# A change to a kernel

A Trainium2 kernel in Tile for eight cores. Each change is traced through the code before it is run; then its result is given, and at the end why.

## The inputs

From the reference program:

~~~python
kernel_name = 'mk_seq_postln_d1_jaxref_r8_ce12b5'
_drawn_inputs = setup_float32
def setup_float32(seed: int=0):
    np.random.seed(seed)
    _w = jnp.asarray
    def _L0_attn_setup():
        import jax, jax.numpy as jnp
        import numpy as np
        LN_EPS = 1e-05
        DENOM_EPS = 1e-06
        NUM_HEADS = 16
        def _layer_norm(x, gamma, beta):
            mu = jnp.mean(x, axis=-1, keepdims=True)
            var = jnp.mean(jnp.square(x - mu), axis=-1, keepdims=True)
            return (x - mu) * jax.lax.rsqrt(var + LN_EPS) * gamma + beta
        key = jax.random.key(0)
        k1, k2, k3 = jax.random.split(key, 3)
        B, L, D = (4, 512, 128)
        x = jax.random.normal(k1, (B, L, D), dtype=jnp.float32)
        gamma = jnp.ones((D,), dtype=jnp.float32)
        beta = jnp.zeros((D,), dtype=jnp.float32)
        Wqkv = jax.random.normal(k2, (D, 3 * D), dtype=jnp.float32) / np.sqrt(D)
        Wout = jax.random.normal(k3, (D, D), dtype=jnp.float32) / np.sqrt(D)
        return {'x': x, 'gamma': gamma, 'beta': beta, 'Wqkv': Wqkv, 'Wout': Wout}
    _L0_attn_in = _L0_attn_setup()
    def _L0_ffn_setup():
        import jax, jax.numpy as jnp
        import numpy as np
        B, S, D, E, F = (2, 256, 128, 14, 256)
        key = jax.random.key(0)
        k = jax.random.split(key, 4)
        h = jax.random.normal(k[0], (B, S, D), dtype=jnp.float32)
        router_w = jax.random.normal(k[1], (D, E), dtype=jnp.float32) * 0.02
        w1 = jax.random.uniform(k[2], (E, D, F), dtype=jnp.float32, minval=-1.0, maxval=1.0) * float(np.sqrt(6.0 / D))
        w2 = jax.random.uniform(k[3], (E, F, D), dtype=jnp.float32, minval=-1.0, maxval=1.0) * float(np.sqrt(6.0 / F))
        b1 = jnp.zeros((E, F), dtype=jnp.float32)
        b2 = jnp.zeros((E, D), dtype=jnp.float32)
        return {'h': h, 'router_w': router_w, 'w1': w1, 'b1': b1, 'w2': w2, 'b2': b2}
    _L0_ffn_in = _L0_ffn_setup()
    _d = {'L0_attn_x': _L0_attn_in['x'], 'L0_attn_gamma': _L0_attn_in['gamma'], 'L0_attn_beta': _L0_attn_in['beta'], 'L0_attn_Wqkv': _L0_attn_in['Wqkv'], 'L0_attn_Wout': _L0_attn_in['Wout'], 'L0_ffn_router_w': _L0_ffn_in['router_w'], 'L0_ffn_w1': _L0_ffn_in['w1'], 'L0_ffn_b1': _L0_ffn_in['b1'], 'L0_ffn_w2': _L0_ffn_in['w2'], 'L0_ffn_b2': _L0_ffn_in['b2']}
    _x0 = _d['L0_attn_x']
    _d['L0_attn_x'] = jax.random.normal(jax.random.fold_in(jax.random.key(0), 1), (2, 1024, 128), dtype=_x0.dtype)
    del _x0
    return _d
def setup_float32(seed=0):
    import zlib
    import numpy as np
    out = dict(_drawn_inputs(seed))
    spreads = {'L0_attn_gamma': (1.0, 0.6),
     'L0_attn_beta': (0.0, 0.1),
     'L0_ffn_b1': (0.0, 0.784),
     'L0_ffn_b2': (0.0, 0.769)}
    factors = {}
    for name, (base, spread) in spreads.items():
        noise = np.random.default_rng([zlib.crc32(name.encode()), seed]).standard_normal(out[name].shape)
        drawn = base * np.exp(spread * noise) if base else spread * noise
        out[name] = jnp.asarray(drawn.astype(out[name].dtype))
    for name, factor in factors.items():
        out[name] = (out[name] * factor).astype(out[name].dtype)
    return out
def setup_inputs():
    return {k: jnp.asarray(v).astype(jnp.bfloat16) for k, v in setup_float32(0).items()}
~~~

## The kernel

This version passes the check below.

~~~python
import numpy as np
from contextlib import ExitStack
from concourse import mybir, bass
from concourse.libnrt import logical_to_physical_core_id, get_dma_mask_from_physical, PhysicalAddress
ACT = mybir.ActivationFunctionType
ALU = mybir.AluOpType
X = mybir.AxisListType.X
bf = mybir.dt.bfloat16
f32 = mybir.dt.float32
E, F, D, H, HD = 14, 256, 128, 16, 8
L = D - 1
W = (11, 1, 1, 0, 0, 1, 0, 8, 2)
def input_shard_spec():
    return {"L0_attn_x": ("core_a", ("core_b", "hbm"), None)}
def kernel(tc, ins, outs):
    nc = tc.nc
    x = ins["L0_attn_x"][:, :, :]
    gamma = ins["L0_attn_gamma"][:]
    beta = ins["L0_attn_beta"][:]
    wqkv = ins["L0_attn_Wqkv"][:, :]
    wout = ins["L0_attn_Wout"][:, :]
    wr = ins["L0_ffn_router_w"][:, :]
    w1 = ins["L0_ffn_w1"][:, :, :]
    b1 = ins["L0_ffn_b1"][:, :]
    w2 = ins["L0_ffn_w2"][:, :, :]
    b2 = ins["L0_ffn_b2"][:, :]
    out = outs[0][:, :, :]
    stack = ExitStack()
    G = [list(range(8))]
    V, S, T, GP = nc.vector, nc.scalar, nc.tensor, nc.gpsimd
    with (
        tc.sbuf_pool(name="sb", bufs=1) as P,
        tc.sbuf_pool(name="hidp", bufs=12) as HP,
        tc.psum_pool(name="ps", bufs=1) as PS,
        tc.manual_schedule(),
    ):
        def sb(shape, dt, name):
            return P.tile(shape, dt, name=name)
        def bank(b, name, n=128, dt=f32):
            return PS.tile([128, n], dt, name=name, offset=2048 * b)
        xb = sb([128, 2, D], bf, "xb")
        wq_s = sb([128, 3 * D], bf, "wq_s")
        wg = sb([128, 3 * D], bf, "wg")
        gam = sb([128, 1], bf, "gam")
        bet = sb([128, 1], bf, "bet")
        wo_s = sb([128, D], bf, "wo_s")
        w1raw = sb([128, E, F], bf, "w1raw")
        w1p = sb([128, E, F], bf, "w1p")
        w2s = sb([128, E, 2, D], bf, "w2s")
        wr_s = sb([128, E], bf, "wr_s")
        b2_s = sb([128, D], bf, "b2_s")
        GP.memset(b2_s[:], 0.0)
        nc.sync.dma_start(out=xb[:, 0, :], in_=x[0, 0:128, :])
        nc.sync.dma_start(out=xb[:, 1, :], in_=x[0, 128:256, :])
        nc.sync.dma_start(out=wq_s[:], in_=wqkv)
        nc.sync.dma_start(out=gam[:], in_=gamma.unsqueeze(1), allow_slow_non_contiguous=True)
        nc.sync.dma_start(out=bet[:], in_=beta.unsqueeze(1), allow_slow_non_contiguous=True)
        S.preload_act_table_set("natural_log_exp_and_others")
        def load_w1(a, b):
            nc.sync.dma_start(out=w1raw[:, a:b, :], in_=w1[a:b].rearrange("e d f -> d e f"))
        load_w1(0, 4)
        load_w1(4, 8)
        nc.sync.dma_start(out=wo_s[:], in_=wout)
        nc.sync.dma_start(out=wr_s[:], in_=wr)
        load_w1(8, E)
        nc.sync.dma_start(out=w1p[L:D, :, :], in_=b1.unsqueeze(0))
        nc.sync.dma_start(out=b2_s[0:E, :], in_=b2)
        ident = sb([128, 128], bf, "ident")
        GP.memset(ident[:], 0.0)
        GP.affine_select(out=ident[:], in_=ident[:], compare_op=ALU.not_equal, fill=1.0, base=0,
                         pattern=[[-1, 128]], channel_multiplier=1)
        m16 = sb([128, H], f32, "m16")
        GP.memset(m16[:], 1.0)
        GP.affine_select(out=m16[:], in_=m16[:], compare_op=ALU.is_ge, fill=0.0, base=0,
                         pattern=[[-HD, H]], channel_multiplier=1)
        GP.affine_select(out=m16[:], in_=m16[:], compare_op=ALU.is_ge, fill=0.0, base=HD - 1,
                         pattern=[[HD, H]], channel_multiplier=-1)
        cm = sb([128, 128], bf, "cm")
        GP.affine_select(out=cm[:], in_=ident[:], compare_op=ALU.not_equal, fill=-1.0, base=-L,
                         pattern=[[0, 128]], channel_multiplier=1)
        GP.affine_select(out=cm[:], in_=cm[:], compare_op=ALU.not_equal, fill=0.0, base=-2 * L,
                         pattern=[[1, 128]], channel_multiplier=1)
        dmy = sb([128, 256], bf, "dmy")
        V.memset(dmy[:], 0.0)
        pd = bank(5, "pd", 256)
        def warm(n):
            for _ in range(n):
                T.matmul(pd[:], lhsT=dmy[:, 0:128], rhs=dmy[:], start=True, stop=True)
        ones = sb([1, 256], bf, "ones")
        V.memset(ones[:], 1.0)
        neg1 = sb([128, 1], f32, "neg1")
        V.memset(neg1[:], -1.0)
        epsln = sb([128, 1], f32, "epsln")
        V.memset(epsln[:], 1e-5)
        epsd = sb([128, 128], bf, "epsd")
        GP.memset(epsd[:], 0.0)
        left = np.float32(1e-6)
        for r in range(3):
            part = np.float32(np.asarray([left]).view(np.uint32)[0:1].__and__(np.uint32(0xFFFF0000)).view(np.float32)[0])
            GP.memset(epsd[32 * r:32 * r + 1, :], float(part))
            left = np.float32(left - part)
        onesd = sb([128, 256], bf, "onesd")
        GP.memset(onesd[:], 1.0)
        va = [sb([128, H, HD + 1], bf, f"va{j}") for j in range(2)]
        yT = [sb([128, 128], bf, f"yT{j}") for j in range(2)]
        for j in range(2):
            V.memset(va[j][:, :, HD:HD + 1], 1.0)
            V.memset(yT[j][96:128, :], 1.0)
        ident2 = sb([128, 128], bf, "ident2")
        V.tensor_scalar(out=ident2[:], in0=ident[:], scalar1=2.0, scalar2=None, op0=ALU.mult)
        vpid = V.partition_id()
        spid = nc.sync.partition_id()
        GP.tensor_tensor(out=wg[:], in0=wq_s[:], in1=gam[:].to_broadcast([128, 3 * D]), op=ALU.mult)
        pT = [bank(6 + j, f"pT{j}", 128, bf) for j in range(2)]
        pv = [bank(j, f"pv{j}") for j in range(2)]
        pk = [bank(2 + j, f"pk{j}") for j in range(2)]
        pq = bank(4, "pq", 256)
        T.matmul(pq[:], lhsT=ones[:, 0:128], rhs=ones[:], start=True, stop=False)
        warm(W[0])
        st1 = sb([128, 2, 6], f32, "st1")
        mv1 = sb([128, 2, 2], f32, "mv1")
        rs1 = sb([128, 2], f32, "rs1")
        xc = [sb([128, D], bf, f"xc{j}") for j in range(2)]
        for j in range(2):
            V.bn_stats(out=st1[:, j, :], in_=xb[:, j, :])
            V.bn_aggr(out=mv1[:, j, :], in_=st1[:, j, :])
            S.activation(out=rs1[:, j:j + 1], in_=mv1[:, j, 1:2], func=ACT.Ln, bias=epsln[:])
            S.activation(out=rs1[:, j:j + 1], in_=rs1[:, j:j + 1], func=ACT.Exp, scale=-0.5)
        for j in range(2):
            V.tensor_scalar(out=xc[j][:], in0=xb[:, j, :], scalar1=mv1[:, j, 0:1], scalar2=None, op0=ALU.subtract)
        zed = sb([128, 1024], bf, "zed")
        gat = [nc.dram_tensor(f"gat{j}", [8, 128, 128], bf) for j in range(2)]
        pio = sb([128, 1], f32, "pio")
        nmh = sb([128, 2], bf, "nmh")
        nml = sb([128, 2], bf, "nml")
        nmd = sb([128, 2], f32, "nmd")
        woc = sb([128, D], bf, "woc")
        stw = sb([128, 6], f32, "stw")
        mvw = sb([128, 2], f32, "mvw")
        xh = [sb([128, D], bf, f"xh{j}") for j in range(2)]
        xnT = [sb([128, 128], bf, f"xnT{j}") for j in range(2)]
        def beta_mm(j, kv):
            p, c = (pk, D) if kv == "k" else (pv, 2 * D)
            T.matmul(p[j][:], lhsT=bet[:].to_broadcast([128, 128]), rhs=wq_s[:, c:c + D], start=True, stop=False)
        for j in range(2):
            V.tensor_scalar(out=xh[j][:], in0=xc[j][:], scalar1=rs1[:, j:j + 1], scalar2=None, op0=ALU.mult)
            T.transpose(pT[j][:], xh[j][:], ident[:])
            if j == 0:
                beta_mm(0, "k")
                beta_mm(0, "v")
        beta_mm(1, "k")
        for j in range(2):
            V.tensor_copy(xnT[j][:], pT[j][:])
        for j in range(2):
            T.matmul(pk[j][:], lhsT=xnT[j][:], rhs=wg[:, D:2 * D], start=False, stop=True)
            T.matmul(pv[j][:], lhsT=xnT[j][:], rhs=wg[:, 2 * D:3 * D], start=False, stop=True)
            if j == 0:
                beta_mm(1, "v")
        T.matmul(pq[:], lhsT=wq_s[:, 0:D], rhs=bet[:].to_broadcast([128, 256]), start=False, stop=False)
        for j in range(2):
            T.matmul(pq[:, j * 128:(j + 1) * 128], lhsT=wg[:, 0:D], rhs=xnT[j][:], start=False, stop=(j == 1))
        pws = {}
        def center(h, b):
            pws[h] = bank(b, f"pw{h}", 512)
            T.matmul(pws[h][:], lhsT=cm[:], rhs=w1raw[:, 2 * h:2 * h + 2, :].rearrange("p e f -> p (e f)"), start=True, stop=True)
        def center_out(eng, h):
            o, i = w1p[0:L, 2 * h:2 * h + 2, :], pws[h][0:L, :].rearrange("p (e f) -> p e f", e=2)
            if eng is S:
                S.activation(out=o, in_=i, func=ACT.Copy)
            else:
                V.tensor_copy(o, i)
        ek = [sb([128, D], bf, f"ek{j}") for j in range(2)]
        ks = [sb([128, D], bf, f"ks{j}") for j in range(2)]
        def vh(j):
            return pv[j][:].rearrange("p (h e) -> p h e", h=H)
        rk = [sb([128, D], bf, f"rk{j}") for j in range(2)]
        for j in range(2):
            S.activation(out=ek[j][:], in_=pk[j][:], func=ACT.Exp)
        V.tensor_scalar(out=rk[0][:], in0=pk[0][:], scalar1=0.0, scalar2=None, op0=ALU.max)
        S.activation(out=va[1][:, :, 0:HD], in_=vh(1), func=ACT.Copy)
        V.tensor_copy(va[0][:, :, 0:HD], vh(0))
        V.tensor_scalar(out=rk[1][:], in0=pk[1][:], scalar1=0.0, scalar2=None, op0=ALU.max)
        for j in range(2):
            V.tensor_scalar(out=ks[j][:], in0=ek[j][:], scalar1=1.0, scalar2=None, op0=ALU.min)
        center(0, 6)
        pkk = bank(2, "pkk", 36)
        parts = [(rk, 0), (ks, 0), (rk, 1), (ks, 1)]
        for i, (kk, j) in enumerate(parts):
            for g in range(4):
                T.matmul(pkk[32 * g:32 * g + 32, :], lhsT=kk[j][:, 32 * g:32 * g + 32], rhs=va[j][:, 4 * g:4 * g + 4, :],
                         start=(i == 0), stop=(i == 3))
        center(1, 7)
        center(2, 0)
        center(3, 1)
        kvc = sb([128, 36], bf, "kvc")
        V.bn_stats(out=stw[:], in_=wo_s[:])
        V.tensor_copy(kvc[:], pkk[:])
        kva = sb([128, 8, 4, 9], bf, "kva")
        with tc.collective(replica_groups=G, shared_outs=[kva[:]], sems=1) as cc:
            inc = cc.remote_dma_broadcast_einops(kva[:].rearrange("p r a e -> p r (a e)"), kvc[:],
                                                 remote_sem=cc.sems[0], repeat="R p f -> S p R f")
            cc.wait_inc(cc.sems[0], inc, acquire=[kva[:]])
        V.memset(w2s[0:1, :, 0, 0:1], 0.0)
        V.bn_aggr(out=mvw[:], in_=stw[:])
        nc.sync.dma_start(out=w2s[:, 0:7], in_=w2[0:7].rearrange("e (p c) d -> p e c d", c=2))
        GP.tensor_scalar(out=nmh[:], in0=mv1[:, :, 0], scalar1=-1.0, scalar2=None, op0=ALU.mult)
        GP.tensor_tensor(out=nmd[:], in0=mv1[:, :, 0], in1=nmh[:], op=ALU.add)
        GP.tensor_scalar(out=nml[:], in0=nmd[:], scalar1=-1.0, scalar2=None, op0=ALU.mult)
        GP.tensor_tensor(out=woc[:], in0=wo_s[:], in1=mvw[:, 0:1].to_broadcast([128, D]), op=ALU.subtract)
        GP.memset(zed[:], 0.0)
        GP.iota(pio[:], pattern=[[0, 1]], base=0, channel_multiplier=1, allow_small_or_imprecise_dtypes=True)
        iob = sb([128, E, 128], bf, "iob")
        GP.iota(iob[:], pattern=[[1, E], [0, 128]], base=0, channel_multiplier=0, allow_small_or_imprecise_dtypes=True)
        for j in range(2):
            nc.sync.dma_start(out=gat[j][:, :, :].flatten().rearrange("(p f) -> p f", p=128), in_=zed[:])
        nc.sync.dma_start(out=w2s[:, 7:14], in_=w2[7:14].rearrange("e (p c) d -> p e c d", c=2))
        eq = sb([128, 256], bf, "eq")
        qT = sb([128, 256], bf, "qT")
        S.activation(out=eq[:], in_=pq[:], func=ACT.Exp, bias=neg1[:])
        center_out(S, 0)
        V.scalar_tensor_tensor(out=qT[:], in0=eq[:], scalar=1.0, in1=pq[:], op0=ALU.min, op1=ALU.max)
        center_out(V, 1)
        center_out(S, 2)
        center_out(S, 3)
        pwr = bank(3, "pwr", E)
        T.matmul(pwr[:], lhsT=cm[:], rhs=wr_s[:], start=True, stop=True)
        center(4, 6)
        center_out(S, 4)
        pden = bank(4, "pden", 256)
        T.matmul(pden[:], lhsT=epsd[:], rhs=onesd[:], start=True, stop=False)
        center(5, 7)
        center(6, 2)
        wrh = sb([128, E], bf, "wrh")
        wrl = sb([128, E], bf, "wrl")
        kvs = sb([128, 4, 9], f32, "kvs")
        mine = kva[:, bass.ds((vpid // 4) * 4, 4)].rearrange("p r a e -> p a e r")
        ksbd = sb([128, 4, 4, HD], bf, "ksbd")
        kvbd = sb([128, 4, 4, HD], bf, "kvbd")
        m44 = m16[:].rearrange("p (g a) -> p g a", g=4).unsqueeze(3).to_broadcast([128, 4, 4, HD])
        V.tensor_reduce(out=kvs[:, :, HD:HD + 1], in_=mine[:, :, HD:HD + 1, :], axis=X, op=ALU.add)
        V.tensor_tensor(out=ksbd[:], in0=kvs[:, :, HD:HD + 1].unsqueeze(1).to_broadcast([128, 4, 4, HD]), in1=m44, op=ALU.mult)
        V.tensor_reduce(out=kvs[:, :, 0:HD], in_=mine[:, :, 0:HD, :], axis=X, op=ALU.add)
        V.tensor_copy(wrh[:], pwr[:])
        V.tensor_tensor(out=kvbd[:], in0=kvs[:, :, 0:HD].unsqueeze(1).to_broadcast([128, 4, 4, HD]), in1=m44, op=ALU.mult)
        T.matmul(pden[:], lhsT=ksbd[:].rearrange("p g a e -> p (g a e)"), rhs=qT[:], start=False, stop=True)
        center_out(V, 5)
        pr = [bank(j, f"pr{j}") for j in range(2)]
        for j in range(2):
            T.matmul(pr[j][:], lhsT=ident2[:], rhs=xb[:, j, :], start=True, stop=False)
            for nm in (nmh, nml):
                T.matmul(pr[j][:], lhsT=ident2[:], rhs=nm[:, j:j + 1].to_broadcast([128, D]), start=False, stop=False)
        pnum = bank(6, "pnum", 256)
        T.matmul(pnum[:], lhsT=kvbd[:].rearrange("p g a e -> p (g a e)"), rhs=qT[:], start=True, stop=True)
        warm(W[6])
        lden = sb([128, 256], f32, "lden")
        rden = sb([128, 256], f32, "rden")
        attT = sb([128, 256], bf, "attT")
        cj = [slice(0, 128), slice(128, 256)]
        st2 = sb([128, 6], f32, "st2")
        mv2 = sb([128, 2], f32, "mv2")
        rs2 = sb([128, 2], f32, "rs2")
        for j in range(2):
            S.activation(out=lden[:, cj[j]], in_=pden[:, cj[j]], func=ACT.Ln)
        for j in range(2):
            S.activation(out=rden[:, cj[j]], in_=lden[:, cj[j]], func=ACT.Exp, scale=-1.0)
        for j in range(2):
            V.tensor_tensor(out=attT[:, cj[j]], in0=pnum[:, cj[j]], in1=rden[:, cj[j]], op=ALU.mult)
            T.matmul(pr[j][:], lhsT=attT[:, cj[j]], rhs=woc[:], start=False, stop=True)
        center_out(S, 6)
        warm(W[7])
        ya = [sb([128, D], bf, f"ya{j}") for j in range(2)]
        pU = [bank(2 + 2 * j, f"pU{j}", 128, bf) for j in range(2)]
        ssq = sb([128, 1], f32, "ssq")
        sqj = sb([128, D], bf, "sqj")
        S.activation(out=sqj[:], in_=pr[0][:], func=ACT.Square, accum_out=ssq[:])
        S.activation(out=rs2[:, 0:1], in_=ssq[:], func=ACT.Ln, scale=1.0 / D, bias=epsln[:])
        S.activation(out=rs2[:, 0:1], in_=rs2[:, 0:1], func=ACT.Exp, scale=-0.5)
        V.bn_stats(out=st2[:], in_=pr[1][:])
        V.tensor_tensor(out=wrl[:], in0=pwr[:], in1=wrh[:], op=ALU.subtract)
        V.bn_aggr(out=mv2[:], in_=st2[:])
        S.activation(out=rs2[:, 1:2], in_=mv2[:, 1:2], func=ACT.Ln, bias=epsln[:])
        S.activation(out=rs2[:, 1:2], in_=rs2[:, 1:2], func=ACT.Exp, scale=-0.5)
        S.preload_act_table_set("gelu_and_others")
        def y_scale(j):
            V.tensor_tensor(out=ya[j][:], in0=pr[j][:], in1=rs2[:, j:j + 1].to_broadcast([128, 128]), op=ALU.mult)
            T.transpose(pU[j][:], ya[j][:], ident[:])
        def y_out(j):
            V.tensor_copy(yT[j][0:L, :], pU[j][0:L, :])
        plog = [bank(3 + 2 * j, f"plog{j}", E) for j in range(2)]
        mx8 = sb([128, 2, 8], f32, "mx8")
        ix8 = sb([128, 2, 8], mybir.dt.uint32, "ix8")
        ixb = sb([128, 2], bf, "ixb")
        lg = sb([128, 2, E], f32, "lg")
        th = sb([128, 2, E], f32, "th")
        dn = sb([128, 2, E + 1], f32, "dn")
        V.memset(dn[:, :, E:E + 1], -1.0 / E)
        pp = sb([128, 2], f32, "pp")
        ixT = sb([128, 256], bf, "ixT")
        ohT = [sb([128, 128], bf, f"ohT{j}") for j in range(2)]
        mk = sb([128, E, 256], bf, "mk")
        GR = [(0, 0, 2), (0, 2, 4), (0, 6, 4), (0, 10, 4), (1, 0, 4), (1, 4, 4), (1, 8, 4), (1, 12, 2)]
        SLOT = [6, 0, 6, 4, 0, 6, 4, 0]
        POOL = (1, 3)
        HALVES = (1, 3, 5, 6)
        NG = len(GR)
        phs, hids = {}, {}
        def logits(j):
            T.matmul(plog[j][:], lhsT=yT[j][:], rhs=wrh[:], start=True, stop=False)
            T.matmul(plog[j][:], lhsT=yT[j][:], rhs=wrl[:], start=False, stop=True)
        def up(g, k0=0, k1=4):
            j, a, n = GR[g]
            ph = phs[g] if k0 else PS.tile([128, 4, 2, 128], f32, name=f"ph{g}", offset=2048 * SLOT[g])
            for k in range(k0, min(n, k1)):
                for c in range(2):
                    T.matmul(ph[:, k, c, :], lhsT=w1p[:, a + k, c::2], rhs=yT[j][:],
                             start=(k % 2 == 0 and c == 0), stop=(k % 2 == 1 and c == 1))
            phs[g] = ph
        def max_idx(j):
            V.max_index(out=ix8[:, j, :], in_max=mx8[:, j, :], in_values=plog[j][:])
        def index_T(j):
            pix = bank(4 - 2 * j, f"pix{j}")
            T.matmul(pix[:], lhsT=ixb[:, j:j + 1].to_broadcast([128, 128]), rhs=ident[:], start=True, stop=True)
            return pix
        def gelu(g):
            j, a, n = GR[g]
            hid = HP.tile([128, 4, 2, 128], bf, name="hid", tag="hid")
            S.activation(out=hid[:, 0:n], in_=phs[g][:, 0:n], func=ACT.Gelu)
            hids[g] = hid
        def mask_tile(j, a, n):
            c = slice(128 * j, 128 * j + 128)
            V.tensor_tensor(out=mk[:, a:a + n, c], in0=ixT[:, c].unsqueeze(1).to_broadcast([128, n, 128]),
                            in1=iob[:, a:a + n, :], op=ALU.is_equal)
        def mask_both(a, b):
            for e in range(a, b):
                V.tensor_scalar(out=mk[:, e, :], in0=ixT[:], scalar1=float(e), scalar2=None, op0=ALU.is_equal)
        def mult(g):
            j, a, n = GR[g]
            eng, step = GP if g in POOL else V, 2 if g in HALVES else n
            hm = []
            for k in range(0, n, step):
                t = HP.tile([128, 4, 2, 128], bf, name="hm", tag="hm")
                eng.tensor_tensor(
                    out=t[:, 0:step], in0=hids[g][:, k:k + step],
                    in1=mk[:, a + k:a + k + step, 128 * j:128 * j + 128].unsqueeze(2).to_broadcast([128, step, 2, 128]), op=ALU.mult)
                hm += [t[:, i] for i in range(step)]
            return hm
        def down(g, hm, k0=0, k1=4):
            j, a, n = GR[g]
            for k in range(k0, min(n, k1)):
                for c in range(2):
                    T.matmul(po[j][:], lhsT=hm[k][:, c, :], rhs=w2s[:, a + k, c, :],
                             start=(g in (0, 4) and k == 0 and c == 0), stop=(g == 7 and k == 1 and c == 1))
        def onehot_T(j):
            GP.tensor_scalar(out=ohT[j][:], in0=ixT[:, 128 * j:128 * j + 128], scalar1=pio[:], scalar2=None, op0=ALU.is_equal)
        st3 = sb([128, 2, 6], f32, "st3")
        mv3 = sb([128, 2, 2], f32, "mv3")
        rs3 = sb([128, 2], f32, "rs3")
        ep3 = sb([128, 2], f32, "ep3")
        sd3 = sb([128, 2], f32, "sd3")
        res = [sb([128, D], bf, f"res{j}") for j in range(2)]
        yp = [sb([128, D], bf, f"yp{j}") for j in range(2)]
        def bias_mm(j):
            T.matmul(po[j][:], lhsT=ohT[j][:], rhs=b2_s[:], start=False, stop=False)
        def residual_mm(j):
            T.matmul(po[j][:], lhsT=ident[:], rhs=yp[j][:], start=False, stop=(j == 0))
        def final_scale(j):
            V.scalar_tensor_tensor(out=res[j][:], in0=po[j][:], scalar=mv3[:, j, 0:1],
                                   in1=rs3[:, j:j + 1].to_broadcast([128, 128]), op0=ALU.subtract, op1=ALU.mult)
        def gather(cc):
            for arm in tc.SwitchCoreId([mybir.EngineType.Pool], n=128):
                r = arm.logical % 8
                dst = logical_to_physical_core_id(arm.logical - r, arm.node_id_4)
                pa = PhysicalAddress.from_phys(dst, node_id=arm.node_id_4)
                if r != 0:
                    msk = get_dma_mask_from_physical(int(arm) % 128, dst)
                    for j in range(2):
                        cc.remote_dma(gat[j][r, :, :], res[j][:], remote_sem=cc.sems[j], pid=pa.pnc,
                                      routing_id=pa.rid, dma_engine_mask=msk)
                else:
                    tot = 0
                    for s in range(1, 8):
                        sp = logical_to_physical_core_id(arm.logical + s, arm.node_id_4)
                        tot += bin(get_dma_mask_from_physical(sp, dst)).count("1")
                    for j in range(2):
                        cc.wait_inc(cc.sems[j], tot, acquire=[gat[j][:, :, :]])
        cc = stack.enter_context(tc.collective(replica_groups=G, shared_outs=[gat[0][:, :, :], gat[1][:, :, :]], sems=2))
        cc.wait_entry_barrier(synchronizes=[gat[0][:, :, :], gat[1][:, :, :]])
        y_scale(0)
        warm(W[8])
        y_scale(1)
        y_out(0)
        y_out(1)
        logits(0)
        up(0)
        up(1, 0, 2)
        logits(1)
        up(1, 2, 4)
        gelu(0)
        gelu(1)
        def max_val(j):
            V.max(out=mx8[:, j, :], in_=plog[j][:])
        def diff(j):
            V.tensor_tensor(out=lg[:, j, :], in0=plog[j][:], in1=mx8[:, j, 0:1].to_broadcast([128, E]), op=ALU.subtract)
        def index_col(j):
            V.tensor_copy(ixb[:, j:j + 1], ix8[:, j, 0:1])
        max_val(0)
        max_idx(0)
        index_col(0)
        pix0 = index_T(0)
        max_val(1)
        diff(0)
        max_idx(1)
        V.tensor_copy(ixT[:, 0:128], pix0[:])
        index_col(1)
        diff(1)
        mask_tile(0, 0, 6)
        onehot_T(0)
        up(2)
        pix1 = index_T(1)
        V.tensor_copy(ixT[:, 128:256], pix1[:])
        up(3)
        gelu(2)
        S.activation(out=th[:], in_=lg[:], func=ACT.Tanh, scale=0.5)
        po = [bank(3, "po0"), bank(2, "po1")]
        hm0 = mult(0)
        hm1 = mult(1)
        up(4)
        down(0, hm0)
        mask_both(6, 10)
        gelu(3)
        up(5)
        V.tensor_scalar(out=dn[:, :, 0:E], in0=th[:], scalar1=-0.5, scalar2=0.5, op0=ALU.mult, op1=ALU.add)
        hm2 = mult(2)
        mask_both(10, 12)
        mask_tile(1, 0, 4)
        V.reciprocal(out=dn[:], in_=dn[:])
        mask_both(12, E)
        hm3 = mult(3)
        gelu(4)
        down(1, hm1, 0, 2)
        down(2, hm2)
        up(6)
        gelu(5)
        down(1, hm1, 2, 4)
        up(7)
        hm4 = mult(4)
        mask_tile(1, 4, 2)
        V.tensor_reduce(out=pp[:], in_=dn[:], axis=X, op=ALU.add)
        bias_mm(0)
        down(3, hm3, 0, 2)
        down(4, hm4)
        gelu(6)
        hm5 = mult(5)
        V.tensor_scalar(out=yp[0][:], in0=ya[0][:], scalar1=pp[:, 0:1], scalar2=None, op0=ALU.mult)
        gelu(7)
        S.preload_act_table_set("sqrt_and_others")
        hm6 = mult(6)
        hm7 = mult(7)
        GP.tensor_tensor(out=yp[1][:], in0=ya[1][:], in1=pp[:, 1:2].to_broadcast([128, 128]), op=ALU.mult)
        GP.tensor_tensor(out=ep3[:], in0=pp[:], in1=pp[:], op=ALU.mult)
        onehot_T(1)
        GP.tensor_scalar(out=ep3[:], in0=ep3[:], scalar1=1e-5, scalar2=None, op0=ALU.mult)
        down(5, hm5)
        down(3, hm3, 2, 4)
        residual_mm(0)
        residual_mm(1)
        down(6, hm6)
        bias_mm(1)
        down(7, hm7)
        def std3(j):
            V.bn_aggr(out=mv3[:, j, :], in_=st3[:, j, :])
            S.activation(out=sd3[:, j:j + 1], in_=mv3[:, j, 1:2], func=ACT.Sqrt, bias=ep3[:, j:j + 1])
        def rstd3(j):
            V.reciprocal(out=rs3[:, j:j + 1], in_=sd3[:, j:j + 1])
        V.bn_stats(out=st3[:, 0, :], in_=po[0][:])
        std3(0)
        V.bn_stats(out=st3[:, 1, :], in_=po[1][:])
        rstd3(0)
        std3(1)
        final_scale(0)
        rstd3(1)
        final_scale(1)
        gather(cc)
        ov = out.rearrange("b (s j q) d -> j (b s) (q d)", s=4, j=2)
        with tc.If(spid == 0):
            for j in range(2):
                nc.sync.dma_start(out=out[0, j * 128:(j + 1) * 128, :], in_=res[j][:])
            for j in range(2):
                nc.sync.dma_start(out=ov[j, 1:8], in_=gat[j][1:8, :, :].rearrange("r q d -> r (q d)"))
        stack.close()
~~~

## The check

Each version is built for the chip and then run in the instruction-level simulator with its race detector on. The run must end, and the outputs must be finite and agree with the reference within bounds. A version can fail by a data race, a semaphore race, a deadlock, NaN or inf, wrong values, a read of memory that it has not written, or a refusal by the build. The simulator fills memory that was never written with NaN and refuses most reads of bytes that still belong to an earlier tile. Tile gives a tile its slot at its first write; tiles of one tag take their slots in the order in which the code first writes them, while other ready work may be reordered; a deadlock over slots is found when the kernel is built. The race detector takes semaphore waits and drains, with what follows from them, as order. Queue order serves between TensorE's matmuls and transposes, except in the row-tile case below; on another engine it does not order a compute instruction's write after an earlier compute instruction's read, whatever the distance. It also counts as data races, when nothing orders them, two engines on one PSUM bank and 32-partition quadrant, reads included; two matmuls from different row tiles of one tiling mode into one bank and quadrant; and two Pool instructions in which different Q7 cores both read or both write the same 16 partitions, the cores being counted from each operand's start partition. A wait on an engine's compute instruction covers its earlier compute instructions. Most reads of SBUF or PSUM bytes last written under another tensor's name are refused, padding included.

## Change 1, to the kernel above

~~~diff
--- before.py
+++ after.py
@@ -176,11 +176,8 @@
         rk = [sb([128, D], bf, f"rk{j}") for j in range(2)]
         for j in range(2):
             S.activation(out=ek[j][:], in_=pk[j][:], func=ACT.Exp)
-        V.tensor_scalar(out=rk[0][:], in0=pk[0][:], scalar1=0.0, scalar2=None, op0=ALU.max)
-        S.activation(out=va[1][:, :, 0:HD], in_=vh(1), func=ACT.Copy)
-        V.tensor_copy(va[0][:, :, 0:HD], vh(0))
-        V.tensor_scalar(out=rk[1][:], in0=pk[1][:], scalar1=0.0, scalar2=None, op0=ALU.max)
-        for j in range(2):
+            S.activation(out=va[j][:, :, 0:HD], in_=vh(j), func=ACT.Copy)
+            V.tensor_scalar(out=rk[j][:], in0=pk[j][:], scalar1=0.0, scalar2=None, op0=ALU.max)
             V.tensor_scalar(out=ks[j][:], in0=ek[j][:], scalar1=1.0, scalar2=None, op0=ALU.min)
         center(0, 6)
         pkk = bank(2, "pkk", 36)
@@ -389,12 +386,9 @@
         warm(W[8])
         y_scale(1)
         y_out(0)
-        y_out(1)
         logits(0)
         up(0)
         up(1, 0, 2)
-        logits(1)
-        up(1, 2, 4)
         gelu(0)
         gelu(1)
         def max_val(j):
@@ -404,6 +398,9 @@
         def index_col(j):
             V.tensor_copy(ixb[:, j:j + 1], ix8[:, j, 0:1])
         max_val(0)
+        y_out(1)
+        logits(1)
+        up(1, 2, 4)
         max_idx(0)
         index_col(0)
         pix0 = index_T(0)
~~~

### Trace

1. The diff, in order.
 - Hunk 1 regroups the k/v evacuation. Per j it now runs ScalarE `Exp` into `ek[j]`, ScalarE `Copy` from `vh(j)` into `va[j]`, and VectorE `rk[j]` and `ks[j]`. It touches PSUM banks 2, 3 (`pk`) and 0, 1 (`pv`). `va[0]` moves from VectorE to ScalarE.
 - Hunk 2a removes `y_out(1)`, `logits(1)` and `up(1, 2, 4)` from before `gelu(0)`.
 - Hunk 2b puts those three after `max_val(0)`, hence after `gelu(0)` and `gelu(1)`. It touches `yT[1]`, `pU[1]` (bank 4), `plog[1]` (bank 5) and `ph1`.

2. Hunk 1, operands. `S.activation(out=va[j][:, :, 0:HD], in_=vh(j), func=ACT.Copy)` with j=0 reads `pv[0]` viewed [128,16,8] and writes bf16 SBUF. ScalarE may read PSUM and write SBUF, so this is legal. Column `HD` is filled by `V.memset(va[j][:, :, HD:HD + 1], 1.0)`, which is unchanged.

3. Hunk 1, bank sharing. Do ScalarE `Exp` on `pk[0]` and VectorE `max` on `pk[0]` collide in bank 2? The Trainium skill's PSUM page counts two reads by different engines on one bank and quadrant as a collision. Both access the same tile, and Tile serializes two engines on one bank within a tensor, so a wait separates them. For j=1 it is bank 3 with the same closure. `pv[j]` now has only ScalarE as reader.

4. Hunk 1, consumers. `ks[0]` needs `ek[0]`, traced just before it; `ks[1]` needs `ek[1]`. The `pkk` matmuls need `rk`, `ks` and `va`, all traced earlier. `pkk` at bank 2 replaces `pk[0]` once its readers finish. No wait forms a cycle, since each instruction depends only on earlier ones.

5. Hunk 2, `y_out(1)` and `logits(1)`. VectorE now runs `y_scale(1)`, `y_out(0)`, `max_val(0)`, `y_out(1)`. `max_val(0)` needs only `logits(0)`, which needs `yT[0]`, `wrh` and `wrl`. `logits(1)` follows `y_out(1)`, so `yT[1]` rows 0:127 are filled, row 127 by the memset. `max_val(1)` comes later still. `index_T(0)` uses `bank(4 - 2 * j)` = bank 4, formerly `pU[1]`; its last reader `y_out(1)` is still traced first. This closes.

6. Hunk 2, `up(1, ...)`. `GR[1] = (0, 2, 4)`, so j=0, a=2, n=4, and `SLOT[1] = 0`. The tile is `[128, 4, 2, 128]` f32, 4096 bytes, banks 0 and 1. Each k takes 2*128*4 = 1024 bytes.
 - `up(1, 0, 2)`: k=0 writes bytes 0-1023, k=1 writes 1024-2047, which is all of bank 0.
 - `up(1, 2, 4)`: k=2 writes 2048-3071, k=3 writes 3072-4095, which is all of bank 1, into `phs[g] if k0`, the same tile.

7. Does `gelu(1)` still find k=2 and 3 written? It runs `S.activation(out=hid[:, 0:n], in_=phs[g][:, 0:n], func=ACT.Gelu)` with n=4, so it reads all 4096 bytes. In the new text the order is `up(0)`, `up(1, 0, 2)`, `gelu(0)`, `gelu(1)`, `max_val(0)`, `y_out(1)`, `logits(1)`, `up(1, 2, 4)`. The schedule is manual, and dependencies follow the traced order: the later matmuls are a write after `gelu(1)`'s read. They therefore wait for `gelu(1)`, and cannot precede it.

8. What lies in bank 1 then? `pr = [bank(j, f"pr{j}") for j in range(2)]` puts `pr1` in bank 1; its matmuls wrote bytes 0-511 of the bank under that name. Before it, `center(3, 1)` filled the whole bank as `pw3`. Nothing has written bank 1 as `ph1`. `gelu(1)` thus reads 2048 bytes per partition last written under other names, which the check refuses.

9. `gelu(0)` for comparison: `GR[0]` has n=2, `up(0)` writes k=0 and 1 and the read is 0:2, so all of it is written. The fault is confined to `gelu(1)`. Could a race come first? The `ph1` allocation waits for the release of `pr0` and `pr1`, and `gelu(1)` waits for the bank 0 matmuls, which come after that; the later `up(1, 2, 4)` waits on `gelu(1)`. All accesses are ordered.

10. Were the stale bytes accepted, `hid` for experts 4 and 5 of j=0 would be wrong, but that lies behind the refusal. Hunk 1 is expected to be harmless. The forecast is a refused read in `gelu(1)` of the upper half of `ph1`, on every schedule, since that half is filled only afterwards.

Verdict before the run: it reads memory that it has not written, or goes out of bounds (chance of passing: 2 in 100).

### Result

The version read memory that it had not written, or went out of bounds.

~~~text
concourse.bass_interp.WorkerFailure: Worker process crashed during simulation: 1 (exit code 1), 2 (exit code 1), 3 (exit code 1), 4 (exit code 1), 5 (exit code 1), 6 (exit code 1), 7 (exit code 1), 8 (exit code 1)
Worker 1 raised RuntimeError: Attempt to read data for psum tensor ph1_419 (id: 27) accessed memory that's potentially conflicting with
- pw3_275 (line 40, id: 13)
- pr1_332 (line 40, id: 20)
~~~

## Trying a fix

Step 8 found this fault. In the message `ph1_419` is `gelu(1)`'s source, and `pw3_275` and `pr1_332` are bank 1's earlier owners. The repair must put `up(1, 2, 4)` before `gelu(1)`; it reads only `yT[0]`, so `y_out(1)` and `logits(1)` can stay deferred.

~~~diff
--- before.py
+++ after.py
@@ -390,4 +390,5 @@
         up(0)
         up(1, 0, 2)
+        up(1, 2, 4)
         gelu(0)
         gelu(1)
@@ -401,5 +402,4 @@
         y_out(1)
         logits(1)
-        up(1, 2, 4)
         max_idx(0)
         index_col(0)
~~~

All four experts of `ph1` are now written before `gelu(1)` reads them. Bank 1's last reader under the name `pr1`, `y_scale(1)`, is traced earlier, so the slot closes without a cycle. `y_out(1)` still precedes `logits(1)` and the reuse of bank 4 by `pix0`. The regrouped evacuation keeps the same values and adds no reader out of order. A second fault hidden behind the crash is the remaining, small risk. Chance of passing: 93 in 100.

The patched version passed the check.

The pass confirms that filling bank 1 before `gelu(1)` is enough in the simulator; the patched version was not run on a chip. It cures the fault. "It reads only `yT[0]`" is too narrow: `up` also takes `lhsT=w1p[:, a + k, c::2]`, traced earlier. Given up is the deferral of `up(1, 2, 4)`, which now precedes `logits(1)`. Splitting `gelu(1)` by halves, with the second half below `up(1, 2, 4)`, would be another repair; it was not run. Hunk 1 was not tested alone.

## Why change 1 failed

The rule that decides is the check's: most reads of SBUF or PSUM bytes last written under another tensor's name are refused, and `gelu(1)`'s read on ScalarE is one of them. Before the change, both `up(1, ...)` calls stood above `gelu(1)`, so every byte that it read had been written under its own tile's name.

A chip's result would be harmed (not run): by the code's order, experts 4 and 5 of each core's first 128 tokens would take Gelu of old PSUM contents, wrong for tokens whose mask selects those experts.

The trace in hindsight. Steps 6 to 8 decided it: the split of 4096 bytes into two banks, the traced order around `gelu(1)`, and the earlier owners of bank 1. Recounted, 1024 bytes per k and experts a + 2 = 4 and a + 3 = 5 stand. The patched version keeps hunk 1's regrouping and the later `y_out(1)` and `logits(1)`, and its pass bears out steps 3 to 5 in the simulator. Step 10's stale values remain not run.

To carry over. When the matmuls that fill one PSUM tile are split and a part is moved down, compare the slice that the first reader takes with the blocks written above it; a later write is ordered after that read and cannot supply it.
